# A change to a kernel

A Trainium2 kernel in raw Bass. Each change is traced through the code before it is run; then its result is given, and at the end why.

## The inputs

From the reference program:

~~~python
kernel_name = 'mk_seq_postln_d2_jaxref_r8_c44c4c'
~~~

The reference program's inputs, by name, type and shape:

~~~text
L0_attn_x: float32 [4, 512, 128]
L0_attn_Wq: float32 [128, 512]
L0_attn_Wkv: float32 [128, 1024]
L0_attn_Wout: float32 [512, 128]
L0_attn_lambda_q1: float32 [32]
L0_attn_lambda_k1: float32 [32]
L0_attn_lambda_q2: float32 [32]
L0_attn_lambda_k2: float32 [32]
L0_attn_gamma: float32 [64]
L0_ffn_input_patterns: float32 [1024, 128]
L0_ffn_process_input_weights: float32 [512, 1024]
L0_ffn_process_values: float32 [512, 64]
L0_ffn_output_input_weights: float32 [1024, 64]
L0_ffn_output_patterns: float32 [1024, 128]
L1_attn_W_in: float32 [128, 384]
L1_attn_b_in: float32 [384]
L1_attn_W_out: float32 [128, 128]
L1_attn_b_out: float32 [128]
L1_attn_gamma: float32 [128]
L1_attn_beta: float32 [128]
L1_ffn_router_w: float32 [8, 128]
L1_ffn_w_fc: float32 [8, 512, 128]
L1_ffn_w_proj: float32 [8, 128, 512]
L1_ffn_shared_fc: float32 [512, 128]
L1_ffn_shared_proj: float32 [128, 512]
~~~

## The kernel

This version passes the check below. Parts that the changes do not touch are left out, as marked.

~~~python
from contextlib import ExitStack
import math
import numpy as np
import concourse.bass as bass
from concourse import mybir
F32 = mybir.dt.float32
F16 = mybir.dt.float16
ALU = mybir.AluOpType
ACT = mybir.ActivationFunctionType
AX = mybir.AxisListType
P = 128
D = 128
B = 4
S = 512
T = B * S
NT = T // P
TPB = S // P
# ... lines 18 to 20 left out
DH1 = 8
RD = DH1 // 2
# ... lines 23 to 29 left out
WSCALE = 64.0
# ... lines 31 to 39 left out
class AttnPlan:
    def __init__(self, layer):
# ... lines 42 to 44 left out
        self.dh = DH0 if layer == 0 else DH1
        self.scale = self.dh ** -0.5
# ... lines 47 to 71 left out
    def use(self, w, s, kind, i=0, last=False):
        n = self.before(w, last)
        ahead = not (last and w >= self.W - 2)
        for step in range(4):
            for pair in range(self.J // 2 if ahead else 0):
# ... lines 77 to 89 left out
def attention(nc, M, plan):
    A, L, J, W = plan, plan.layer, plan.J, plan.W
    PS = M.PS
# ... lines 93 to 95 left out
    with ctx:
# ... lines 97 to 111 left out
        hi_done = sem("hi_done", 0)
# ... lines 113 to 133 left out
        def _(sp):
# ... lines 135 to 139 left out
            def wait(s, value):
                sp.wait_ge(s, value)
                if not isinstance(value, int):
                    sp.sem_inc(carried, 1)
# ... lines 144 to 150 left out
            def load_stack(g):
                for stack, blk, part in A.stack_rows(M):
                    if L == 0:
                        n, src = NQK // 2, M.qk0_dram[g, part]
                    else:
                        n, src = J, M.qk_dram[part, g * J * DH1:(g + 1) * J * DH1, :]
# ... lines 157 to 163 left out
            if L == 0:
                M.load_weights(sp, weights_in)
                for par in range(2):
                    sp.sem_inc(sums_out[par], 1)
# ... lines 168 to 172 left out
            else:
# ... lines 174 to 180 left out
                for g in range(W):
                    sp.sem_inc(stack_in[g], 16 * A.nd)
# ... lines 183 to 242 left out
        def _(pool):
            def wait(s, value):
                pool.wait_ge(s, value)
                if not isinstance(value, int):
                    pool.sem_inc(pool_carried, 1)
            if L == 0:
# ... lines 249 to 251 left out
                pool.sem_inc(divided, 1)
                def batch(b, first, last):
# ... lines 254 to 256 left out
                    for w in range(W):
# ... lines 258 to 274 left out
                        for i in (2 * (w - 2), 2 * (w - 2) + 1):
# ... lines 276 to 280 left out
                            if kind < 2:
                                ins = nc.gpsimd.tensor_tensor(o[kind], o[kind], M.rsum[kind][:, hp, :], ALU.mult)
# ... lines 283 to 290 left out
            else:
                def turn_q(n):
                    raw = M.raw
                    wait(proj_out, 5 * n + 2)
                    nc.gpsimd.tensor_tensor(M.raw[:, 0, :], M.raw[:, 0, :], M.cos[:], ALU.mult)
                    nc.gpsimd.tensor_tensor(M.raw[:, 1, :], M.raw[:, 1, :], M.sin[:], ALU.mult).then_inc(pool_own, 1)
# ... lines 297 to 303 left out
                    nc.gpsimd.tensor_tensor(M.qk[:, 0, 1, 0, :], M.raw[:, 0, :], M.qk[:, 0, 0, 0, :], ALU.subtract)\
                      .then_inc(q_split, 1)
                def take_v(n):
# ... lines 307 to 309 left out
                    nc.gpsimd.tensor_tensor(
                        M.Vn[:].rearrange("p k (h e) -> p k h e", e=32)[:, :, :, 0:DH1],
                        M.raw[:, 4, :].rearrange("p (k h e) -> p k h e", k=4, e=DH1),
                        M.bv[:].rearrange("p (k h e) -> p k h e", k=1, e=DH1).broadcast_to([P, 4, NQK, DH1]),
                        ALU.add).then_inc(v_next, 1)
                def copy_v(region):
                    cols = (slice(None), slice(None), slice(4 * region, 4 * region + 4), slice(0, DH1))
                    nc.gpsimd.tensor_copy(M.V[:].rearrange("p k (h e) -> p k h e", e=32)[cols],
                                          M.Vn[:].rearrange("p k (h e) -> p k h e", e=32)[cols]).then_inc(v_copied, 1)
# ... lines 319 to 340 left out
                nc.gpsimd.tensor_tensor(M.x[:], M.x[:], M.bo[:].rearrange("p (o d) -> p o d", o=1).broadcast_to([P, NT, D]),
                                        ALU.add)
        @block.tensor
        def _(pe):
            pe.sem_inc(pv_done, A.credit)
# ... lines 346 to 375 left out
            def project(i, nb):
                pe.wait_ge(xb_in, 16 * (nb + 1))
                if i == 0 and not (isinstance(nb, int) and nb == 0):
                    pe.wait_ge(o_evac, 1 + W * (nb - 1))
                if not (isinstance(nb, int) and nb == 0 and i == 0):
                    pe.wait_ge(proj_out, 5 * nb + i)
                if i < 4:
                    w_ = (M.WinR if i % 2 else M.Win)[:, (i // 2) * D:(i // 2 + 1) * D]
                    mm = pe.matmul(PS[:, 7, :], w_, M.xb[:], start=True, stop=True)
                else:
                    for c in range(4):
                        mm = pe.matmul(PS[:, 7, c * D:(c + 1) * D], M.xb[:, c * P:(c + 1) * P], M.Win[:, 2 * D:3 * D],
                                       start=True, stop=True)
                mm.then_inc(proj_ready, 1)
# ... lines 390 to 399 left out
            def product(k, b, heads, last):
                w, kt = k // 4, k % 4
                bank = A.banks[w % 2]
                if kt == 0 and heads[0] == 0:
# ... lines 404 to 408 left out
                for j in heads:
                    slot = (k * J + j) % PRING
                    pe.wait_ge(exp_done, 4 * W * J * b + J * k + j + 1)
                    if L == 0:
                        hp = w // 2
                        mm = pe.matmul(PS[64 * j:64 * j + 64, bank, :],
                                       M.V[:, kt, hp * P + DV0 * j:hp * P + DV0 * (j + 1)], M.Pr[:, slot, :],
                                       start=(kt == 0), stop=(kt == 3), skip_group_check=True)
                    else:
                        h = w * J + j
                        mm = pe.matmul(PS[32 * j:32 * j + 32, bank, :], M.V[:, kt, 32 * h:32 * h + 32], M.Pr[:, slot, :],
# ... lines 420 to 429 left out
                if heads[-1] == J - 1:
# ... lines 431 to 435 left out
            else:
                for i in range(5):
                    project(i, 0)
# ... lines 439 to 447 left out
            def batch(b, last):
                base = A.U0 + b * A.UB
                for k in range(4 * W):
                    w, s = k // 4, k % 4
                    ahead = not (last and w >= W - 2)
                    g = (w + 2) % W
                    nk, nb = (k + 1) % (4 * W), b if k < 4 * W - 1 else b + 1
                    if ahead and s == 0 and (L == 1 or g % 4 == 0):
# ... lines 456 to 459 left out
                    written = turn - (J // 2 if ahead else 0) if turn_due else None
                    if L == 0:
                        if scores_left:
                            score_t(nk, nb, 0)
                        if ahead:
# ... lines 465 to 470 left out
                    else:
                        for place in range(2):
                            if scores_left:
                                score_t(nk, nb, 2 * place)
                            if ahead:
# ... lines 476 to 479 left out
                            if not last and (w, s, place) in A.proj:
                                project(A.proj[(w, s, place)], b + 1)
# ... lines 482 to 487 left out
        def _(act):
            def exp(k, b, j):
# ... lines 490 to 493 left out
                nc.scalar.activation(M.Pr[:, n % PRING, :], PS[:, 4 + n % 2, :], ACT.Exp, scale=A.scale)\
                  .then_inc(exp_done, 1)
            def high_parts(base, local, name):
# ... lines 497 to 500 left out
                nc.scalar.activation(M.qk[:, int(name[1]), part], PS[:, bank:bank + 2, :], ACT.Copy).then_inc(hi_done, 1)
            def take_projection(i, nb):
# ... lines 503 to 510 left out
                if i < 4:
                    bias = M.bqk[:, (0, 2, 1, 3)[i]:(0, 2, 1, 3)[i] + 1]
                    nc.scalar.activation(M.raw[:, i, :], PS[:, 7, :], ACT.Identity, bias=bias).then_inc(proj_out, 1)
# ... lines 514 to 527 left out
            act.sem_inc(o_evac, 1)
            if L == 0:
                act.sem_inc(sums_evac, 1)
# ... lines 531 to 559 left out
        def _(dve):
# ... lines 561 to 571 left out
            def piece(base, local, name, hi_count):
# ... lines 573 to 575 left out
                if name[0] == "v":
                    nc.vector.tensor_copy(M.Vn[:, c:c + 2, :], PS[:, bank:bank + 2, :]).then_inc(sm_free, 1)
                else:
                    part = 0 if name[0] == "q" else 2
                    dve.wait_ge(hi_done, hi_count)
                    nc.vector.tensor_tensor(M.qk[:, int(name[1]), part + 1], PS[:, bank:bank + 2, :],
                                            M.qk[:, int(name[1]), part], ALU.subtract).then_inc(sm_free, 1)
            def turn_k(i, n, own0):
                raw = M.raw
                if i == 0:
                    dve.wait_ge(proj_out, 5 * n + 3)
                    nc.vector.tensor_tensor(raw[:, 2, :], raw[:, 2, :], M.cos[:], ALU.mult).then_inc(own, 1)
                elif i == 1:
                    dve.wait_ge(proj_out, 5 * n + 4)
                    nc.vector.tensor_tensor(raw[:, 3, :], raw[:, 3, :], M.sin[:], ALU.mult).then_inc(own, 1)
# ... lines 591 to 598 left out
                else:
                    dve.wait_ge(own, own0 + 4)
                    nc.vector.tensor_tensor(M.qk[:, 0, 3, 0, :], raw[:, 2, :], M.qk[:, 0, 2, 0, :], ALU.subtract)\
                      .then_inc(k_split, 1)
            def copy_v(region):
                cols = slice(region * P, (region + 1) * P)
                nc.vector.tensor_copy(M.V[:, :, cols], M.Vn[:, :, cols]).then_inc(v_copied, 1)
            hi0 = 4
            if L == 0:
                link = Links(dve, own)
                dve.wait_ge(weights_in, 16 * M.n_l0)
                link(nc.vector.tensor_tensor(M.lamp[:], M.lam[:].rearrange("p (a b) d -> p a b d", b=2)[:, :, 0, :],
                                             M.lam[:].rearrange("p (a b) d -> p a b d", b=2)[:, :, 1, :], ALU.mult))
                link(nc.vector.tensor_reduce(M.lams[:, 0:2], M.lamp[:], AX.X, ALU.add))
                dve.wait_ge(lam_e, 1)
                link(nc.vector.tensor_tensor(M.lams[:, 4:5], M.lams[:, 3:4], M.lams[:, 2:3], ALU.subtract))
                link(nc.vector.tensor_scalar(M.nlam[:], M.lams[:, 4:5], -LAMBDA_INIT, None, ALU.add))
                link(nc.vector.scalar_tensor_tensor(out=M.sign[:, 0:1], in0=M.sign[:, 2:3], scalar=M.nlam[:, 0:1],
                                                    in1=M.sign[:, 1:2], op0=ALU.mult, op1=ALU.add))
# ... lines 618 to 625 left out
            else:
                nc.vector.memset(M.Vn[:], 0.0).then_inc(own, 1)
                dve.wait_ge(own, 1)
                nc.vector.memset(M.Vn[:].rearrange("p k (h e) -> p k h e", e=32)[:, :, :, DH1], 1.0).then_inc(own, 1)
                dve.wait_ge(own, 2)
                nc.vector.tensor_copy(M.V[:], M.Vn[:]).then_inc(own, 1)
# ... lines 632 to 639 left out
            def batch(b, first, last):
                base = A.U0 + b * A.UB
                hi, ni = 0, 0
                for w in range(W):
                    for s in range(4):
# ... lines 645 to 655 left out
                        if s == 0 and w == 2 and not first:
                            dve.wait_ge(csum_in, 16 * b)
                            nc.vector.reciprocal(M.crec[:], M.csum[:]).then_inc(own, 1)
                            dve.wait_ge(own, 5 + b)
                            nc.vector.tensor_scalar(M.crec[:], M.crec[:], M.sign[:, 0:1], None, ALU.mult).then_inc(factors, 1)
# ... lines 661 to 677 left out
def spread(ap, n):
    p, a = ap.shape
    return ap.rearrange("p (a o) -> p a o", o=1).broadcast_to([p, a, n])
def l0_output(nc, M):
    PS = M.PS
# ... lines 683 to 687 left out
    with ctx:
# ... lines 689 to 696 left out
        sq = sem("sq")
# ... lines 698 to 705 left out
        var = sem("var")
        std = sem("std")
# ... lines 708 to 714 left out
        def _(sp):
# ... lines 716 to 719 left out
            sp.dma_start(M.spread[:], M.spread_dram).then_inc(w_in, 16)
# ... lines 721 to 731 left out
        def _(dve):
            link = Links(dve, own)
            dve.wait_ge(csum_in, 16)
            link(nc.vector.reciprocal(M.crec[:], M.csum[:]))
            nc.vector.tensor_scalar(M.crec[:], M.crec[:], M.sign[:, 0:1], None, ALU.mult).then_inc(factors, 1)
            dve.wait_ge(w_in, 16 * 4)
            for h in range(HP):
                ins = nc.vector.tensor_scalar(M.Wout[:, h, :], M.Wout[:, h, :], M.gam0[:, 0:1], 1.0 - LAMBDA_INIT,
                                              ALU.mult, ALU.mult)
            link(ins)
            def invert(b):
                dve.wait_ge(rms, b + 1)
                link(nc.vector.tensor_scalar(M.rmsb[b % 2], M.rmsb[b % 2], EPS_RMS, None, ALU.add))
                nc.vector.reciprocal(M.rmsb[b % 2], M.rmsb[b % 2]).then_inc(inv, 1)
            def norm(b):
                for h in range(HP):
                    o = M.o[:, 0, h, b * S:(b + 1) * S]
                    dve.wait_ge(spr, HP * b + h + 1)
                    nc.vector.tensor_tensor(o, o, PS[:, 2 + h % 2, :], ALU.mult).then_inc(normed, 1)
            def finish(b):
# ... lines 752 to 754 left out
                layernorm(nc, dve, link, M, TPB * b, TPB, var, std, b + 1, done=x1)
# ... lines 756 to 758 left out
            nc.vector.tensor_tensor(o[:, 0], o[:, 0], M.rsum[0][:], ALU.mult)
            link(nc.vector.tensor_tensor(o[:, 1], o[:, 1], M.rsum[1][:], ALU.mult))
# ... lines 761 to 770 left out
        def _(act):
            def square(b):
# ... lines 773 to 776 left out
                nc.scalar.activation(M.sqb[b % 2], M.o[:, 0, :, b * S:(b + 1) * S], ACT.Square).then_inc(sq, 1)
            def root(b):
                act.wait_ge(ms, b + 1)
                if b >= 2:
                    act.wait_ge(spr, HP * (b - 1))
                nc.scalar.activation(M.rmsb[b % 2], PS[:, 4, :], ACT.Sqrt).then_inc(rms, 1)
            square(0)
            root(0)
            square(1)
            for b in range(B):
                if b + 1 < B:
                    root(b + 1)
# ... lines 789 to 792 left out
                act.wait_ge(var, b + 1)
                nc.scalar.activation(M.std[:, 0:TPB], M.mv[:, 0:TPB, 1], ACT.Sqrt, bias=M.eps[:, 0:1]).then_inc(std, 1)
# ... lines 795 to 804 left out
        def _(pe):
            pe.wait_ge(w_in, 16 * 4)
            def mean_squares(b):
                pe.wait_ge(sq, b + 1)
# ... lines 809 to 814 left out
            def spread_factors(b):
                pe.wait_ge(inv, b + 1)
                for h in range(HP):
                    if HP * b + h >= 2:
                        pe.wait_ge(normed, HP * b + h - 1)
                    pe.matmul(PS[:, 2 + h % 2, :], M.spread[:, h * P:(h + 1) * P], M.rmsb[b % 2], start=True, stop=True)\
                      .then_inc(spr, 1)
            def project(b):
                pe.wait_ge(own, 2)
                if b >= 1:
                    pe.wait_ge(yT_c, b)
                for h in range(HP):
                    pe.wait_ge(normed, HP * b + h + 1)
                    mm = pe.matmul(PS[:, 6, :], M.Wout[:, h, :], M.o[:, 0, h, b * S:(b + 1) * S],
                                   start=(h == 0), stop=(h == HP - 1))
                mm.then_inc(yT, 1)
# ... lines 831 to 840 left out
            project(0)
            turn_y(0)
            for b in range(B):
# ... lines 844 to 853 left out
                if b + 1 < B:
                    project(b + 1)
# ... lines 856 to 866 left out
def layernorm(nc, dve, link, M, first, n, var, std, count, out=None, done=None):
# ... lines 868 to 873 left out
    for t in range(n):
        ins = nc.vector.bn_aggr(M.mv[:, t, :], M.stats[:, t, :])
    ins.then_inc(var, 1)
    dve.wait_ge(std, count)
    link(nc.vector.reciprocal(M.rstd[:, 0:n], M.std[:, 0:n]))
    for t in range(n):
        ins = nc.vector.tensor_scalar(out(t), src(t), M.mv[:, t, 0:1], M.rstd[:, t:t + 1], ALU.subtract, ALU.mult)
# ... lines 881 to 884 left out
def ffn(nc, M):
    PS = M.PS
# ... lines 887 to 890 left out
    with ctx:
# ... lines 892 to 904 left out
        spreadb = sem("spread")
        var = sem("var")
        std = sem("std")
# ... lines 908 to 926 left out
        def _(pool):
            nc.gpsimd.memset(M.wscale[:], WSCALE).then_inc(w_sc, 1)
            pool.wait_ge(w_sc, 1)
            for c in range(NC):
# ... lines 931 to 933 left out
                nc.gpsimd.tensor_tensor(M.wtmp[:, c % 2, :], M.wst[:, c % M.NSTAGE, :],
                                        M.wscale[:].broadcast_to([P, 512]), ALU.mult).then_inc(w_sc, 1)
# ... lines 936 to 938 left out
                nc.gpsimd.tensor_tensor(lo, M.wtmp[:, c % 2, :], hi, ALU.subtract).then_inc(w_lo, 1)
# ... lines 940 to 982 left out
        def _(act):
# ... lines 984 to 986 left out
            for c in range(NC):
                act.wait_ge(w_in[c % M.NSTAGE], 16 * (c // M.NSTAGE + 1))
                nc.scalar.activation(M.wh[:, c, :], M.wst[:, c % M.NSTAGE, :], ACT.Copy, scale=WSCALE).then_inc(w_hi, 1)
# ... lines 990 to 993 left out
            nc.scalar.activation(M.rowb[:, 0:N_PROC], M.rowa[:, 0:N_PROC], ACT.Exp, bias=M.tops[:, 8:9]).then_inc(pexp, 1)
# ... lines 995 to 1002 left out
            for i in range(2 * B):
                act.wait_ge(var, i + 1)
                nc.scalar.activation(M.std[:, 0:TPB], M.mv[:, 0:TPB, 1], ACT.Sqrt, bias=M.eps[:, 0:1]).then_inc(std, 1)
        @block.vector
        def _(dve):
# ... lines 1008 to 1017 left out
            link(nc.vector.tensor_scalar(M.rowa[:], PS[0:B, 4:6, :].rearrange("p a b -> p (a b)"), 1.0 / S, None, ALU.mult))
            link(nc.vector.tensor_copy(M.rowc[:], M.rowa[:]))
            take_top(N_IN, K_IN)
            nc.vector.scalar_tensor_tensor(out=M.rowb[:], in0=M.rowc[:], scalar=MSHIFT, in1=M.rowa[:],
                                           op0=ALU.is_equal, op1=ALU.mult).then_inc(rep, 1)
            dve.wait_ge(lin_g, 1)
            link(nc.vector.tensor_copy(M.rowc[:, 0:N_PROC], M.rowa[:, 0:N_PROC]))
            def negate_max():
                nc.vector.tensor_scalar(M.tops[:, 8:9], M.tops[:, 0:1], -1.0, None, ALU.mult).then_inc(pmax, 1)
            take_top(N_PROC, K_PROC, negate_max)
            dve.wait_ge(pexp, 1)
            link(nc.vector.scalar_tensor_tensor(out=M.rowb[:, 0:N_PROC], in0=M.rowc[:, 0:N_PROC], scalar=MSHIFT,
                                                in1=M.rowb[:, 0:N_PROC], op0=ALU.is_equal, op1=ALU.mult))
            link(nc.vector.tensor_reduce(M.tops[:, 9:10], M.rowb[:, 0:N_PROC], AX.X, ALU.add))
            link(nc.vector.reciprocal(M.tops[:, 10:11], M.tops[:, 9:10]))
            nc.vector.tensor_scalar(M.rowb[:, 0:N_PROC], M.rowb[:, 0:N_PROC], M.tops[:, 10:11], None,
                                    ALU.mult).then_inc(rep, 1)
# ... lines 1035 to 1037 left out
            nc.vector.scalar_tensor_tensor(out=M.rowb[:], in0=M.rowc[:], scalar=MSHIFT, in1=M.rowa[:],
                                           op0=ALU.is_equal, op1=ALU.mult).then_inc(rep, 1)
            dve.wait_ge(spreadb, 1)
            def take_xnT(b):
                dve.wait_ge(xnT, b + 1)
                nc.vector.tensor_scalar(M.xT[:, b * S:(b + 1) * S], PS[:, 4 + b % 2, :], M.gb1[:, 0:1], M.gb1[:, 1:2],
                                        ALU.mult, ALU.add).then_inc(xnT_c, 1)
            for b in range(B):
# ... lines 1046 to 1048 left out
                layernorm(nc, dve, link, M, TPB * b, TPB, var, std, 2 * b + 1)
                if b >= 2:
                    dve.wait_ge(xnT, b - 1)
                layernorm(nc, dve, link, M, TPB * b, TPB, var, std, 2 * b + 2, out=lambda t: M.xn[b % 2][:, t, :], done=xn)
# ... lines 1053 to 1055 left out
def l1_output(nc, M):
    PS = M.PS
# ... lines 1058 to 1060 left out
    with ctx:
        oT = sem("oT")
        cx = sem("cx")
        cxT = sem("cxT")
# ... lines 1065 to 1068 left out
        var = sem("var")
        std = sem("std")
        x3 = sem("x3")
        x3T = sem("x3T")
        x3T_c = sem("x3T_c")
        x3T_h = sem("x3T_h")
        lo = sem("lo")
        logit = sem("logit")
        lexp = sem("lexp")
        lsub = sem("lsub")
        block = ctx.enter_context(nc.Block())
        @block.tensor
        def _(pe):
            def turn_o(t):
                if t >= 2:
                    pe.wait_ge(cx, t - 1)
                for g in range(4):
                    mm = pe.transpose(PS[:, t % 2, g * P:(g + 1) * P], M.o[:, g, t * P:(t + 1) * P], M.ident[:])
                mm.then_inc(oT, 1)
            def turn_cx(t):
                pe.wait_ge(cx, t + 1)
                if t >= 2:
                    pe.wait_ge(cxT_c, t - 1)
                pe.transpose(PS[:, 2 + t % 2, 0:P], M.cx[t % 2][:], M.ident[:]).then_inc(cxT, 1)
            def project(t):
                pe.wait_ge(cxT_c, t + 1)
                if t >= 2:
                    pe.wait_ge(y_added, t - 1)
                pe.matmul(PS[:, 4 + t % 2, 0:D], M.cxT[t % 2][:], M.Wo1[:], start=True, stop=True).then_inc(y, 1)
            def turn_x3(b):
                pe.wait_ge(x3, b + 1)
                if b >= 1:
                    pe.wait_ge(lo, b)
                for t in range(TPB):
                    mm = pe.transpose(PS[:, 6, t * P:(t + 1) * P], M.x[:, TPB * b + t, :], M.ident[:])
                mm.then_inc(x3T, 1)
                pe.wait_ge(x3T_c, b + 1)
                for t in range(TPB * b, TPB * (b + 1)):
                    mm = pe.matmul(PS[:, 7, t * NE:(t + 1) * NE], M.xT[:, t * P:(t + 1) * P], M.rT[:], start=True, stop=True)
                mm.then_inc(logit, 1)
            turn_o(0)
            for t in range(NT):
                if t + 1 < NT:
                    turn_o(t + 1)
                turn_cx(t)
                project(t)
                if t % TPB == TPB - 1 and t > TPB:
                    turn_x3(t // TPB - 1)
            turn_x3(B - 1)
        @block.scalar
        def _(act):
            def take_x3T(b):
                act.wait_ge(x3T, b + 1)
                nc.scalar.activation(M.xT[:, b * S:(b + 1) * S], PS[:, 6, :], ACT.Copy).then_inc(x3T_c, 1)
                nc.scalar.activation(M.xTh[:, b * S:(b + 1) * S], PS[:, 6, :], ACT.Copy).then_inc(x3T_h, 1)
            for t in range(NT):
                act.wait_ge(cxT, t + 1)
                if t >= 2:
                    act.wait_ge(y, t - 1)
                nc.scalar.activation(M.cxT[t % 2][:], PS[:, 2 + t % 2, 0:P], ACT.Copy).then_inc(cxT_c, 1)
                if t % TPB == TPB - 1:
                    act.wait_ge(var, t // TPB + 1)
                    nc.scalar.activation(M.std[:, 0:TPB], M.mv[:, 0:TPB, 1], ACT.Sqrt, bias=M.eps[:, 0:1]).then_inc(std, 1)
                    if t > TPB:
                        take_x3T(t // TPB - 1)
            take_x3T(B - 1)
            act.wait_ge(lsub, 1)
            nc.scalar.activation(M.rt[:, 0], M.rt[:, 0], ACT.Exp).then_inc(lexp, 1)
        @block.vector
        def _(dve):
            link = Links(dve, own)
            def take_lo(b):
                dve.wait_ge(x3T_h, b + 1)
                nc.vector.tensor_tensor(M.xTl[:, b * S:(b + 1) * S], PS[:, 6, :], M.xTh[:, b * S:(b + 1) * S],
                                        ALU.subtract).then_inc(lo, 1)
            for t in range(NT):
                dve.wait_ge(oT, t + 1)
                heads = PS[:, t % 2, :].rearrange("p (h e) -> p h e", e=32)
                link(nc.vector.reciprocal(M.rden[:], heads[:, :, DH1]))
                nc.vector.tensor_tensor(M.cx[t % 2][:].rearrange("p (h e) -> p h e", e=DH1), heads[:, :, 0:DH1],
                                        spread(M.rden[:], DH1), ALU.mult).then_inc(cx, 1)
                dve.wait_ge(y, t + 1)
                nc.vector.tensor_tensor(M.x[:, t, :], M.x[:, t, :], PS[:, 4 + t % 2, 0:D], ALU.add).then_inc(y_added, 1)
                if t % TPB == TPB - 1:
                    b = t // TPB
                    dve.wait_ge(y_added, t + 1)
                    layernorm(nc, dve, link, M, TPB * b, TPB, var, std, b + 1, done=x3)
                    if b:
                        take_lo(b - 1)
            take_lo(B - 1)
            dve.wait_ge(logit, B)
            lg = PS[:, 7, 0:NT * NE].rearrange("p (t e) -> p t e", e=NE)
            prob, one, two, three = M.rt[:, 0], M.rt1[:, 0], M.rt1[:, 1], M.rt1[:, 2]
            link(nc.vector.tensor_reduce(one, lg, AX.X, ALU.max))
            nc.vector.tensor_tensor(prob, lg, spread(one, NE), ALU.subtract).then_inc(lsub, 1)
            dve.wait_ge(lexp, 1)
            link(nc.vector.tensor_reduce(two, prob, AX.X, ALU.add))
            link(nc.vector.reciprocal(three, two))
            link(nc.vector.tensor_tensor(prob, prob, spread(three, NE), ALU.mult))
            other = prob.rearrange("p t (o e) -> p t o e", o=1).broadcast_to([P, NT, NE, NE])
            mine = prob.rearrange("p t (e o) -> p t e o", o=1).broadcast_to([P, NT, NE, NE])
            tri = M.tri[:].rearrange("p (o e j) -> p o e j", o=1, e=NE).broadcast_to([P, NT, NE, NE])
            nc.vector.tensor_tensor(M.gt[:], other, mine, ALU.is_gt)
            link(nc.vector.tensor_tensor(M.eq[:], other, mine, ALU.is_equal))
            link(nc.vector.tensor_tensor(M.eq[:], M.eq[:], tri, ALU.mult))
            link(nc.vector.tensor_tensor(M.gt[:], M.gt[:], M.eq[:], ALU.add))
            link(nc.vector.tensor_reduce(M.rt[:, 1], M.gt[:], AX.X, ALU.add))
            link(nc.vector.scalar_tensor_tensor(out=M.rt[:, 1], in0=M.rt[:, 1], scalar=1.5, in1=prob,
                                                op0=ALU.is_lt, op1=ALU.mult))
            link(nc.vector.tensor_reduce(one, M.rt[:, 1], AX.X, ALU.add))
            link(nc.vector.tensor_scalar(one, one, 1e-9, None, ALU.max))
            link(nc.vector.reciprocal(two, one))
            link(nc.vector.tensor_scalar(two, two, 1.0 / WSCALE, None, ALU.mult))
            link(nc.vector.memset(M.comb[:], 1.0 / WSCALE))
            link(nc.vector.tensor_tensor(M.comb[:, :, 0:NE], M.rt[:, 1], spread(two, NE), ALU.mult))
def moe(nc, M):
# ... lines 1185 to 1191 stand in the diff
    with ctx:
        h_ready = sem("h_ready")
        h_free = sem("h_free")
        sq_done = sem("sq_done")
        hi_done = sem("hi_done")
        lo_done = sem("lo_done")
        p_done = sem("p_done")
        o_free = sem("o_free")
        own = sem("own")
        var = sem("var")
        std = sem("std")
        carried = sem("carried")
        y_ready = sem("y_ready")
        y_out = [sem(f"y_out{i}") for i in range(2)]
# ... lines 1206 to 1212 stand in the diff
                cols = slice(e * FF + f * P, e * FF + (f + 1) * P)
                xh, xl = M.xTh[:, bass.ds(g * S, S)], M.xTl[:, bass.ds(g * S, S)]
                out = PS[:, u % HB, :]
                pe.matmul(out, M.fch[:, cols], xh, start=True, stop=False)
                pe.matmul(out, M.fch[:, cols], xl, start=False, stop=False)
                pe.matmul(out, M.fcl[:, cols], xh, start=False, stop=True).then_inc(h_ready, 1)
            def project(u, g):
# ... lines 1220 to 1227 stand in the diff
                    w = (e * NF + f) * D
                    pe.matmul(out, hh[:, cols], M.prh[:, w:w + D], start=(f == 0 and t == 0), stop=False,
                              skip_group_check=True)
                    pe.matmul(out, hh[:, cols], M.prl[:, w:w + D], start=False, stop=False, skip_group_check=True)
                    mm = pe.matmul(out, hl[:, cols], M.prh[:, w:w + D], start=False, stop=(f == NF - 1 and t == TPB - 1),
# ... lines 1233 to 1243 stand in the diff
            act.sem_inc(h_free, HB)
            def root(g):
                act.wait_ge(var, g + 1)
                nc.scalar.activation(M.std[:, 0:TPB], M.mv[:, 0:TPB, 1], ACT.Sqrt, bias=M.eps[:, 0:1]).then_inc(std, 1)
            with act.Fori(0, B // 2) as i:
                for k in range(2 * U):
                    g, u = 2 * i + k // U, k % U
                    n = U * g + u
                    if k == U + 4:
# ... lines 1253 to 1278 stand in the diff
                    ins = nc.vector.scalar_tensor_tensor(out=M.acc[half][:, t, :], in0=PS[:, 4 + e % OB, t * D:(t + 1) * D],
                                                         scalar=M.cg[half][:, t, e:e + 1], in1=prev, op0=ALU.mult, op1=ALU.add)
                ins.then_inc(o_free, 1)
            def statistics(g, half):
                dve.wait_ge(o_free, OB + NX * (g + 1))
                if not half:
                    dve.wait_ge(y_ready, 1 + g)
                for t in range(TPB):
                    ins = nc.vector.bn_stats(M.stats[:, t, :], M.acc[half][:, t, :])
                ins.then_inc(own, 1)
                dve.wait_ge(own, 3 * (g - half) + 3 + 2 * half)
                dve.sem_inc(carried, 1)
                for t in range(TPB):
                    ins = nc.vector.bn_aggr(M.mv[:, t, :], M.stats[:, t, :])
                ins.then_inc(var, 1)
            def scale(g, half):
                dve.wait_ge(std, g + 1)
                nc.vector.reciprocal(M.rstd[:, 0:TPB], M.std[:, 0:TPB]).then_inc(own, 1)
                dve.wait_ge(own, 3 * (g - half) + 4 + 2 * half)
                dve.wait_ge(y_out[half], 1 + 8 * (g - half))
                for t in range(TPB):
                    ins = nc.vector.tensor_scalar(M.y[half][:, t, :], M.acc[half][:, t, :], M.mv[:, t, 0:1],
                                                  M.rstd[:, t:t + 1], ALU.subtract, ALU.mult)
                ins.then_inc(y_ready, 1)
            dve.sem_inc(y_ready, 1)
            with dve.Fori(0, B // 2) as i:
                for k in range(2 * U):
                    half, u = k // U, k % U
                    g = 2 * i + half
                    if u == 0:
                        nc.vector.tensor_copy(M.cg[half], M.comb[:, bass.ds(TPB * g, TPB), :])
# ... lines 1310 to 1324 stand in the diff
                combine(NX - 1, 2 * i + 1, 1)
                statistics(2 * i + 1, 1)
                scale(2 * i + 1, 1)
        @block.sync
        def _(sp):
            for half in range(2):
                sp.sem_inc(y_out[half], 1)
            with sp.Fori(0, B // 2) as i:
                for half in range(2):
                    g = 2 * i + half
                    sp.wait_ge(y_ready, 1 + g + 1)
                    sp.dma_start(M.out_dram[bass.ds(g, 1)].rearrange("b (t p) d -> p (b t) d", p=P), M.y[half])\
                      .then_inc(y_out[half], 16)
            for half in range(2):
                sp.wait_ge(y_out[half], 1 + 16 * (B // 2))
class Memory:
    pass
def build(nc, I, out, debug=None):
    M = Memory()
    M.out_dram = out
    with ExitStack() as ctx:
        def sb(name, shape, dt=F32):
            return ctx.enter_context(nc.sbuf_tensor(name, shape, dt))
        def dram(name, shape, dt=F32):
            return nc.dram_tensor(name, shape, dt, kind="Internal").ap()
        M.PS = ctx.enter_context(nc.psum_tensor("PS", [P, 8, BANK], F32))
        M.sums_dram = dram("sums_scratch", [B, 8, 2, S])
        M.r_dram = dram("r_scratch", [B, 16 * S])
        M.qk0_dram = dram("qk0_scratch", [2, 4, 2 * P, S], F16)
        M.qk_dram = dram("qk_scratch", [4, P, S], F16)
        M.x_dram, M.xT_dram = I["x"], I["xT"]
        M.gamma0_dram, M.Wout_dram, M.blk_dram, M.spread_dram = I["gamma0"], I["Wout"], I["blk"], I["spread"]
        M.x = sb("x_tokens", [P, NT, D])
        M.xT = sb("x_transposed", [P, T])
        M.ident = sb("ident", [P, P])
        M.eps = sb("eps", [P, 1])
        M.stats = sb("stats", [P, TPB, 6])
        M.mv = sb("mv", [P, TPB, 2])
        M.std = sb("std", [P, TPB])
        M.rstd = sb("rstd", [P, TPB])
        M.xb = sb("xb", [P, S])
        M.Qs = sb("q_stack", [SROWS + 1, NQK, S], F16)
        M.Ks = sb("k_stack", [SROWS + 1, NQK, S], F16)
        M.Pr = sb("exp_ring", [P, PRING, S])
        M.qk = sb("qk_parts", [P, 2, 4, 2, S], F16)
        M.V = sb("V", [P, 4, 512])
        M.Vn = sb("V_next", [P, 4, 512])
        M.negm = sb("neg_max", [P, 2, 16])
        M.mrow = [sb(f"max_row{i}", [16, P], F16) for i in range(2)]
        M.ones = sb("ones", [P, 32])
        M.actsum = sb("actsum", [P, N_IN // P, B])
        M.ffn_in = ctx.enter_context(nc.semaphore("ffn_in"))
        M.piwT = M.qk[:].rearrange("p h a b c -> p (h a b c)").bitcast(F32).rearrange("p (n c) -> p n c", c=N_PROC)
        with ExitStack() as l0:
# ... lines 1379 to 1390 left out
            def load_l0(sp, sem):
                pairs = [(M.Wq, I["Wq"]), (M.Wkv, I["Wkv"]), (M.ident, I["ident"]), (M.eps, I["eps"])]
# ... lines 1393 to 1399 left out
            M.blk, M.spread = M.Wkv[:, 0:32], M.Wkv[:, 512:1024]
# ... lines 1401 to 1405 left out
            vn, vv = (v[:].rearrange("p a b -> p (a b)") for v in (M.Vn, M.V))
            M.patT, M.oiwT = vn[:, 0:N_IN], vn[:, N_IN:2 * N_IN]
            M.opat = vv[:, 0:1024].rearrange("p (n d) -> p n d", d=D)
            M.pv = vv[:, 1024:1280].rearrange("p (n d) -> p n d", d=D_PV)
            M.sel, M.gb1 = vv[0:B, 1280:1280 + B * P], vv[:, 1792:1794]
# ... lines 1411 to 1420 left out
        with ExitStack() as l1:
# ... lines 1422 to 1427 left out
            M.comb = sb1("comb", [P, NT, NX])
# ... lines 1429 to 1440 left out
                M.xn = [sbf(f"xn{i}", [P, TPB, D]) for i in range(2)]
                M.NSTAGE = 10
                M.wst, M.wtmp = sbf("w_stage", [P, M.NSTAGE, FF]), sbf("w_scaled", [P, 2, FF])
                M.wscale = sbf("w_scale", [P, 1])
                def load_l1(sp, sem):
                    pairs = [(M.Win, I["Win"]), (M.WinR, I["WinR"]), (M.cos, I["cos"]), (M.sin, I["sin"]), (M.bqk, I["bqk"]),
                             (M.Wo1, I["Wo1"]), (M.rT, I["rT"]), (M.tri, I["tri"])]
                    for dst, src in pairs:
                        sp.dma_start(dst[:], src).then_inc(sem, 16)
                    for dst, src in [(M.bv, I["bv"]), (M.bo, I["bo"])]:
                        sp.dma_start(dst[:], src.broadcast_to([P, D])).then_inc(sem, 16)
                M.load_l1, M.n_l1 = load_l1, 10
                def load_chunk(sp, c):
                    e, dst = c % NX, M.wst[:, c % M.NSTAGE, :]
                    if c < NX:
                        return sp.dma_start(dst, I["fcT"][e] if e < NE else I["sfcT"])
                    w = I["prT"][e] if e < NE else I["sprT"]
                    return sp.dma_start(dst.rearrange("p (f d) -> p f d", d=D), w.rearrange("(f p) d -> p f d", p=P))
                M.load_chunk = load_chunk
                ffn(nc, M)
            if debug == "x2":
                return M
            with ExitStack() as l1a:
                def sba(name, shape, dt=F32):
                    return l1a.enter_context(nc.sbuf_tensor(name, shape, dt))
                M.o = sba("o1", [P, 4, T])
                with ExitStack() as at:
                    def sbt(name, shape, dt=F32):
                        return at.enter_context(nc.sbuf_tensor(name, shape, dt))
                    M.raw = sbt("raw", [P, 5, S])
                    attention(nc, M, AttnPlan(1))
                    if debug == "o1":
                        return M
                NW = NX * FF
                wh, wl = (w[:].rearrange("p c n -> p (c n)") for w in (M.wh, M.wl))
                M.fch, M.prh, M.fcl, M.prl = wh[:, 0:NW], wh[:, NW:2 * NW], wl[:, 0:NW], wl[:, NW:2 * NW]
                with ExitStack() as po:
                    def sbp(name, shape, dt=F32):
                        return po.enter_context(nc.sbuf_tensor(name, shape, dt))
                    M.rden = sbp("rden", [P, 16])
                    M.cx = [sbp(f"cx{i}", [P, D]) for i in range(2)]
                    M.cxT = [sbp(f"cxT{i}", [P, P]) for i in range(2)]
                    M.rt, M.rt1 = sbp("rt", [P, 2, NT, NE]), sbp("rt1", [P, 3, NT])
                    vv = M.V[:].rearrange("p a b -> p (a b)")
                    M.gt = vv[:, 0:1024].rearrange("p (t e j) -> p t e j", e=NE, j=NE)
                    M.eq = vv[:, 1024:2048].rearrange("p (t e j) -> p t e j", e=NE, j=NE)
                    qkf = M.qk[:].rearrange("p h a b c -> p (h a b c)")
                    M.xTh, M.xTl = qkf[:, 0:T], qkf[:, T:2 * T]
# ... lines 1489 to 1499 stand in the diff
                    M.cg = [v[:, 1536:1536 + TPB * NX].rearrange("p (t e) -> p t e", e=NX) for v in halves]
                    if debug == "x3":
                        return M
                    moe(nc, M)
    return M
def kernel(**inputs):
    import concourse.bacc as bacc
    from concourse.bass_utils import run_bass_kernel_spmd
    def row(name):
        return np.asarray(inputs[name])
    def laid(a):
        return np.ascontiguousarray(a)
    x = row("L0_attn_x").reshape(T, D)
    Win = row("L1_attn_W_in")
    within = np.arange(DH1)
    within[:RD] = within[:RD].reshape(-1, 2)[:, ::-1].reshape(-1)
    swap = (np.arange(D).reshape(-1, DH1)[:, within]).reshape(-1)
    b_in = row("L1_attn_b_in")
    t = np.arange(S, dtype=np.float32)
    inv_freq = (np.float32(1.0) / np.power(np.float32(10000.0), np.arange(0, RD, 2, dtype=np.float32) / np.float32(RD)))
    freqs = np.repeat(t[:, None] * inv_freq[None, :].astype(np.float32), 2, axis=-1)
    cos = np.ones((DH1, S), np.float32)
    sin = np.zeros((DH1, S), np.float32)
    cos[:RD] = np.cos(freqs).T
    sin[:RD] = np.sin(freqs).T * np.where(np.arange(RD) % 2 == 0, -1.0, 1.0)[:, None]
    blk = np.zeros((P, 32), np.float32)
    blk[:DV0, 0] = 1.0 / DV0
    blk[DV0:, 1] = 1.0 / DV0
    sel = np.zeros((B, B * P), np.float32)
    for b in range(B):
        sel[b, b * P:(b + 1) * P] = 1.0
    half = np.stack([1.0 - np.arange(P) // 16 % 2, np.arange(P) // 16 % 2], axis=1).astype(np.float32)
    spread_rows = np.zeros((P, 4, 2, DV0), np.float32)
    for h in range(4):
        for j in range(2):
# ... lines 1535 to 1538 left out
    arrays = {
# ... lines 1540 to 1542 left out
        "half": half, "spread": spread_rows,
# ... lines 1544 to 1557 left out
        "ident": np.eye(P, dtype=np.float32), "eps": np.full((P, 1), EPS_LN, np.float32), "blk": blk, "sel": sel,
        "cos": laid(np.tile(cos, (D // DH1, 1))), "sin": laid(np.tile(sin, (D // DH1, 1))),
# ... lines 1560 to 1571 left out
~~~

## The check

Each version is built for the chip and then run in the instruction-level simulator with its race detector on. The run must end, and the outputs must be finite and agree with the reference within bounds. A version can fail by a data race, a semaphore race, a deadlock, NaN or inf, wrong values, a read of memory that it has not written, or a refusal by the build. The simulator fills memory that was never written with NaN and refuses most reads of bytes that still belong to an earlier tile.

## Change 1, to the kernel above

~~~diff
--- before.py
+++ after.py
@@ -1185,7 +1185,8 @@
     PS = M.PS
     NF = FF // P
     U = NX * NF
-    HB, OB = 3, 3
+    HB, OB = 4, 3
+    Q = 4
     ctx = ExitStack()
     def sem(name):
         return ctx.enter_context(nc.semaphore(f"moe_{name}"))
@@ -1206,7 +1207,7 @@
         block = ctx.enter_context(nc.Block())
         @block.tensor
         def _(pe):
-            pe.sem_inc(p_done, 2)
+            pe.sem_inc(p_done, Q)
             def hidden(u, g):
                 e, f = u // NF, u % NF
                 pe.wait_ge(h_free, U * g + u + 1)
@@ -1220,8 +1221,8 @@
                 e, f = u // NF, u % NF
                 if f == 0:
                     pe.wait_ge(o_free, NX * g + e + 1)
-                pe.wait_ge(lo_done, 2 + U * g + u + 1)
-                hh, hl = M.hh[u % 2], M.hl[u % 2]
+                pe.wait_ge(lo_done, Q + U * g + u + 1)
+                hh, hl = M.hh[u % Q], M.hl[u % Q]
                 for t in range(TPB):
                     out = PS[:, 4 + e % OB, t * D:(t + 1) * D]
                     cols = slice(t * P, (t + 1) * P)
@@ -1233,11 +1234,12 @@
                                    skip_group_check=True)
                 mm.then_inc(p_done, 1)
             with pe.Fori(0, B // 2) as i:
-                hidden(0, 2 * i)
-                hidden(1, 2 * i)
+                for u in range(HB - 1):
+                    hidden(u, 2 * i)
                 for n in range(2 * U):
-                    if n + 2 < 2 * U:
-                        hidden((n + 2) % U, 2 * i + (n + 2) // U)
+                    ahead = n + HB - 1
+                    if ahead < 2 * U:
+                        hidden(ahead % U, 2 * i + ahead // U)
                     project(n % U, 2 * i + n // U)
         @block.scalar
         def _(act):
@@ -1253,26 +1255,26 @@
                         root(g - 1)
                     act.wait_ge(h_ready, n + 1)
                     act.wait_ge(sq_done, n + 1)
-                    nc.scalar.activation(M.r[u % 2][:], PS[:, u % HB, :], ACT.Relu, scale=1.0 / WSCALE).then_inc(h_free, 1)
+                    nc.scalar.activation(M.r[u % Q][:], PS[:, u % HB, :], ACT.Relu, scale=1.0 / WSCALE).then_inc(h_free, 1)
                     act.wait_ge(h_free, HB + n + 1)
                     act.wait_ge(p_done, n + 1)
-                    nc.scalar.activation(M.hh[u % 2][:], M.r[u % 2][:], ACT.Square).then_inc(hi_done, 1)
+                    nc.scalar.activation(M.hh[u % Q][:], M.r[u % Q][:], ACT.Square).then_inc(hi_done, 1)
                 root(2 * i + 1)
         @block.gpsimd
         def _(pool):
-            pool.sem_inc(sq_done, 2)
+            pool.sem_inc(sq_done, Q)
             with pool.Fori(0, B // 2) as i:
                 for u in range(2 * U):
                     n = 2 * U * i + u
                     pool.wait_ge(h_free, HB + n + 1)
                     pool.wait_ge(lo_done, n + 1)
-                    nc.gpsimd.tensor_tensor(M.sq[u % 2][:], M.r[u % 2][:], M.r[u % 2][:], ALU.mult).then_inc(sq_done, 1)
+                    nc.gpsimd.tensor_tensor(M.sq[u % Q][:], M.r[u % Q][:], M.r[u % Q][:], ALU.mult).then_inc(sq_done, 1)
         @block.vector
         def _(dve):
-            dve.sem_inc(lo_done, 2)
+            dve.sem_inc(lo_done, Q)
             dve.sem_inc(o_free, OB)
             def combine(e, g, half):
-                dve.wait_ge(p_done, 2 + U * g + NF * (e + 1))
+                dve.wait_ge(p_done, Q + U * g + NF * (e + 1))
                 dve.wait_ge(o_free, OB + NX * g + e)
                 for t in range(TPB):
                     prev = (M.xg if e == 0 else M.acc)[half][:, t, :]
@@ -1310,15 +1312,15 @@
                         nc.vector.tensor_copy(M.xg[half], M.x[:, bass.ds(TPB * g, TPB), :]).then_inc(own, 1)
                         dve.wait_ge(own, 3 * (g - half) + 1 + half)
                     n = U * g + u
-                    dve.wait_ge(sq_done, 2 + n + 1)
+                    dve.wait_ge(sq_done, Q + n + 1)
                     dve.wait_ge(hi_done, n + 1)
                     dve.wait_ge(p_done, n + 1)
-                    nc.vector.tensor_tensor(M.hl[u % 2][:], M.sq[u % 2][:], M.hh[u % 2][:], ALU.subtract).then_inc(lo_done, 1)
-                    if u % NF == 1 and u > NF:
+                    nc.vector.tensor_tensor(M.hl[u % Q][:], M.sq[u % Q][:], M.hh[u % Q][:], ALU.subtract).then_inc(lo_done, 1)
+                    if u % NF == 2 and u > NF:
                         combine(u // NF - 1, g, half)
-                    if k == U + 1:
+                    if k == U + 2:
                         combine(NX - 1, g - 1, 0)
-                    if k == U + 3:
+                    if k == U + 4:
                         statistics(g - 1, 0)
                     if k == U + 7:
                         scale(g - 1, 0)
@@ -1489,11 +1491,11 @@
                     l1_output(nc, M)
                     of = M.o[:].rearrange("p g t -> p (g t)")
                     oh = of.bitcast(F16)
-                    M.r = [of[:, i * S:(i + 1) * S] for i in range(2)]
-                    M.sq = [of[:, (2 + i) * S:(3 + i) * S] for i in range(2)]
-                    M.hh = [oh[:, (8 + i) * S:(9 + i) * S] for i in range(2)]
-                    M.hl = [oh[:, (10 + i) * S:(11 + i) * S] for i in range(2)]
-                    vn = M.Vn[:].rearrange("p a b -> p (a b)")
+                    M.r = [of[:, i * S:(i + 1) * S] for i in range(4)]
+                    M.sq = [of[:, (4 + i) * S:(5 + i) * S] for i in range(4)]
+                    M.hh = [oh[:, (16 + i) * S:(17 + i) * S] for i in range(4)]
+                    M.hl = [oh[:, (20 + i) * S:(21 + i) * S] for i in range(4)]
+                    vn, vv = (v[:].rearrange("p a b -> p (a b)") for v in (M.Vn, M.V))
                     halves = [vn, vv]
                     M.acc, M.xg, M.y = ([v[:, 512 * i:512 * (i + 1)].rearrange("p (t d) -> p t d", d=D) for v in halves]
                                         for i in range(3))
~~~

### Trace

1. The diff, hunk by hunk.
 - Constants: `HB, OB` from 3, 3 to 4, 3, and new `Q = 4`. Hidden PSUM banks become 0 to 3; output banks stay 4 to 6.
 - PE: the `p_done` credit becomes Q; `project` waits `lo_done` at Q+n+1 and reads `M.hh[u % Q]`, `M.hl[u % Q]`.
 - PE loop: three `hidden` calls ahead, then `hidden(n+3)` before `project(n)`.
 - ACT: `M.r` and `M.hh` are indexed by `u % Q`.
 - Pool: `sq_done` credit Q, `M.sq[u % Q]`.
 - DVE: `lo_done` credit Q; waits shifted by Q; `combine` moves to `u % NF == 2`; the last combine of half 0 moves from U+1 to U+2; `statistics(g - 1, 0)` moves from U+3 to U+4; `scale` stays at U+7.
 - `build`: four slots each of r, sq, hh, hl in `M.o`; `vv` is defined beside `vn`.

2. Shapes. `M.gt` has 1024 columns for NT·NE·NE = 16·NE², so NE = 8. The shared expert (`e < NE else`) makes NX = 9. The staged chunk of width FF is multiplied by a broadcast of 512, so FF = 512, NF = 4, U = 36. 36 mod 4 = 0, so `u % HB` and `u % Q` agree with the global n across groups; 9 mod 3 = 0 keeps `e % OB` consistent. No slot jump at a group boundary.

3. Do the four slots fit in `M.o`? It holds 4·2048 = 8192 fp32 per partition. r takes fp32 0–2047, sq 2048–4095. hh begins at fp16 16·512 = 8192, which is fp32 4096, and ends at fp16 10240. hl runs fp16 10240–12288, that is fp32 5120–6144. These are disjoint and inside. Each slot is written (Relu, mult, Square, subtract) before it is read, and `vv` names `M.V` as before. The space closes.

4. Does PE overwrite a hidden bank that ACT still reads? `hidden` waits `h_free` at n+1 with credit 4, so Relus 0..n-4 are complete. n = 0 to 3 pass on the credit; n = 4 needs Relu 0, which read bank 0; n = 71 needs Relu 67, bank 3. The bank is free. Output banks 4 to 6 do not meet bank 3.

5. Ring slots. Relu(n) waits `sq_done` n+1 with credit 4, so Pool has finished n-4 on that r slot. Square(n) waits `p_done` n+1, so `project(n-4)` is complete, and that itself waited for hl(n-4), the DVE reader of hh. Pool waits `lo_done` n+1, so hl(n-4) has read its sq slot. The DVE subtract waits `p_done` n+1, which frees its hl slot. Producer waits are Q+n+1 for `sq_done` and `lo_done`, HB+n+1 for `h_free`, and n+1 for the uncredited `hi_done`. All agree with distance four.

6. Does PE stall in its new prefetch? Before `project(n)`, `hidden(n+3)` waits for `h_free` n+4, i.e. Relu(n-1). Relu(n-1) needs sq of n-5, earlier work only. At n = 33 `ahead` = 36, which becomes `hidden(0, 2i+1)`. At n = 69 `ahead` = 72 is skipped. No cycle in this part.

7. `combine(e)` now runs at u = 4e+6 and waits `p_done` Q+U·g+4(e+1), meaning `project(4e+3)`, which needs hl(4e+3), issued already. `project` of expert e=3 (n = 12) needs combine(0), issued at u = 6; the DVE first depends on `project(12)` at n = 16. Combine 7 falls at u = 34, and combine 8 of half 0 at U+2, before combine 0 of half 1 at u = 6. The order of `o_free` increments holds.

8. `own` increments in one trip: copy half 0 = 1, copy half 1 at U = 2, statistics half 0 = 3, scale half 0 = 4, statistics half 1 = 5, scale half 1 = 6. The waits 3·(g-half)+... give the same numbers, since U+4 still lies before U+7.

9. The moved `statistics(g - 1, 0)` also increments `var`. Who waits for `var`? On ACT: `if k == U + 4:` then `root(g - 1)`, whose first line is `act.wait_ge(var, g + 1)`. In trip i = 0, k = 40, g = 1, so `root(0)` waits `var` >= 1. This stands ahead of `act.wait_ge(h_ready, n + 1)` and of the Relu and Square for n = 40. The diff leaves that `k == U + 4` unchanged.

10. When does DVE first raise `var`? Only `statistics` holds `ins.then_inc(var, 1)`, and no `sem_inc` credits `var`. In the new code it is called under `if k == U + 4`, in the DVE body after the subtract of the same k. That subtract waits `sq_done` >= Q+41 = 45 and `hi_done` >= 41 at n = 40.

11. Can those values arrive without `root(0)` returning? `hi_done` gets one increment per ACT Square. Having issued Squares 0 to 39, ACT has given 40. The 41st is Square(40), which stands behind `root(0)` in ACT's own instruction stream. `sq_done` 45 needs Pool's square of n = 40, which waits `h_free` HB+41 = 45, i.e. Relu(40), also behind `root(0)`. So ACT waits for DVE's `statistics`, and DVE waits for ACT's Square(40). With the earlier constant U+3, `statistics` came after subtract 39, which ACT had fed already; the old order had one step of margin and the new one has none.

12. Could another engine break it? PE and Pool increment neither `var` nor `hi_done`. PE stops at `project(40)`, waiting for `lo_done` 45. SP waits on `y_ready` for a scale that never comes. The cycle is closed and does not depend on timing.

13. Weighing: steps 3 to 8 leave the wider rings, banks and counts in order, so no earlier race or bad value is found. The ACT–DVE cycle at k = 40 of the first trip is met on every schedule. The forecast is a hang.

Verdict before the run: it deadlocks (chance of passing: 3 in 100).

### Result

The version deadlocked.

~~~text
DeadlockException: Deadlock detected!
simulate(): machine quiescent with 36 timeline(s) still parked — deadlock:
  core 0 I-10125: parked on SemWait { wait: SyncWait { sync_type: semaphore, id: 234, ant_name: Some("moe_sq_done"), wait_mode: sem_ge_reg, wait_value: None, wait_reg: Some("DVE_tmp_10121") }, receive_overhead_ns: 11 }
  core 0 I-10630: parked on SemWait { wait: SyncWait { sync_type: semaphore, id: 243, ant_name: Some("moe_y_ready"), wait_mode: sem_ge_reg, wait_value: None, wait_reg: Some("SP_tmp_10457") }, receive_overhead_ns: 0 }
  core 0 I-8125: parked on SemWait { wait: SyncWait { sync_type: semaphore, id: 236, ant_name: Some("moe_lo_done"), wait_mode: sem_ge_reg, wait_value: None, wait_reg: Some("PE_tmp_8122") }, receive_overhead_ns: 29 }
~~~

## Trying a fix

Steps 9 to 11 found this fault. The three printed waits fit it: DVE on `moe_sq_done`, PE on `moe_lo_done`, SP on `moe_y_ready`. Their register-held counts and ACT's wait are not shown. `root(g - 1)` has to follow the moved `statistics` by one step, at U + 5.

~~~diff
--- before.py
+++ after.py
@@ -1252,5 +1252,5 @@
                     g, u = 2 * i + k // U, k % U
                     n = U * g + u
-                    if k == U + 4:
+                    if k == U + 5:
                         root(g - 1)
                     act.wait_ge(h_ready, n + 1)
~~~

ACT now issues Relu and Square 40 before `root(0)`, so subtract 40 and `statistics` can run and raise `var`. `root` stays ahead of DVE's `scale` at U + 7, so `std` arrives in time; the counts of `var`, `std` and `own` do not change. The remaining risk is a race in the four-slot rings that the hang hid, but distance four agrees everywhere. A pass is likely. Chance of passing: 92 in 100.

The patched version passed the check.

The pass confirms that root before Relu(41) gives `statistics` what it needs, and that the check finds no race in the wider rings; the patched version was not run on a chip. The patch cures the fault and keeps all of the change, with the one step between `statistics` and root that stood before. Putting `statistics` back at `U + 3` would also break the cycle by the code; that was not tried.

## Why change 1 failed

The rule comes from the code: a wait that can be met only by work behind it in the same order never returns. Before the change `statistics` at `U + 3` needed only work that ScalarE issued before root at `U + 4`. The Trainium skill's hang-debugging page lists unsatisfiable semaphore waits as a cause of hangs, and ScalarE's queue is strict FIFO, so a chip would hang too (not run).

The trace in hindsight. Steps 9 to 11 decided it: root waits `var` at k = 40, its only increment now follows subtract 40, and that subtract needs Relu(40) and Square(40). The recount agrees: `sq_done` 45, `hi_done` 41 and `h_free` 45.

The message does not show ScalarE's `var` wait, so that link rests on the code. The patched version moves only root and leaves the rings and combine positions of steps 3 to 8 as the change made them; its pass bears those steps out for this check. NE, NX and FF are defined in left-out lines, and step 2 infers them from printed uses; the cycle at `U + 4` does not need their values.

To carry over. When a statement that raises a semaphore moves to a later loop index on one engine, compare that index with the index at which the other engine waits for it, and check that nothing before the raise needs work issued after that wait.
